# A change to a kernel

A Trainium2 kernel in raw Bass. Each change is traced through the code before it is run; then its result is given, and at the end why.

## The inputs

From the reference program:

~~~python
kernel_name = 'mk_gnn_preln_d4_gnn_r8_35d8ca'
~~~

The reference program's inputs, by name, type and shape:

~~~text
x: float32 [12500, 64]
src: int32 [212500]
dst: int32 [212500]
edge_attr_32: float32 [212500, 32]
L0_gnn_Wh: float32 [4, 64, 64]
L0_gnn_weight: float32 [256, 64]
L1_gnn_W: float32 [64, 128]
L1_gnn_b: float32 [64]
L2_gnn_W1: float32 [64, 128]
L2_gnn_as1: float32 [8, 16]
L2_gnn_ad1: float32 [8, 16]
L2_gnn_b1: float32 [128]
L2_gnn_W2: float32 [128, 128]
L2_gnn_as2: float32 [8, 16]
L2_gnn_ad2: float32 [8, 16]
L2_gnn_b2: float32 [128]
L2_gnn_W3: float32 [128, 64]
L2_gnn_as3: float32 [1, 64]
L2_gnn_ad3: float32 [1, 64]
L2_gnn_b3: float32 [64]
L2_gnn_Wp: float32 [64, 64]
L2_gnn_bp: float32 [64]
L3_gnn_u: float32 [64]
L3_gnn_W1a: float32 [96, 128]
L3_gnn_b1a: float32 [128]
L3_gnn_W1b: float32 [128, 128]
L3_gnn_b1b: float32 [128]
L3_gnn_W1c: float32 [128, 64]
L3_gnn_b1c: float32 [64]
L3_gnn_W2a: float32 [129, 128]
L3_gnn_b2a: float32 [128]
L3_gnn_W2b: float32 [128, 64]
L3_gnn_b2b: float32 [64]
~~~

## The kernel

This version passes the check below. Parts that the changes do not touch are left out, as marked.

~~~python
from contextlib import ExitStack
import numpy as np
import concourse.bass as bass
from concourse import mybir
F32 = mybir.dt.float32
BF16 = mybir.dt.bfloat16
I32 = mybir.dt.int32
ALU = mybir.AluOpType
ACT = mybir.ActivationFunctionType
AX = mybir.AxisListType
P = 128
N = 12500
E = 212500
D = 64
DE = 32
NT = -(-N // P)
NP = NT * P
GT = 16
GROUP = GT * P
NG = -(-E // (4 * GROUP)) * 4
IT = NG // 2
T = NG * GT
EP = T * P
TB = T // P
HEADS, CH = 8, 16
# ... lines 26 to 30 left out
QT = 4
QUADS = GT // QT
BANK = 512
CHUNK = NT // 7
CHUNKS = [slice(t, t + CHUNK) for t in range(0, NT, CHUNK)]
G4 = range(4)
B2 = range(2)
# ... lines 38 to 40 left out
class Tally:
    def __init__(self, ph, name, per_turn=0, inc=1, ahead=0):
        self.sem, self.per_turn, self.inc, self.ahead = ph.sem(name), per_turn, inc, ahead
    def at(self, it, n):
        return it * (self.per_turn * self.inc) + (n * self.inc + self.ahead)
# ... lines 46 to 57 left out
    def sb(self, name, shape, dt=F32):
        return self.stack.enter_context(self.nc.sbuf_tensor(f"{self.name}_{name}", shape, dt))
    def ps(self, name, shape, dt=F32):
        return self.stack.enter_context(self.nc.psum_tensor(f"{self.name}_{name}", shape, dt))
    def sem(self, name):
        s = self.nc.alloc_semaphore(f"{self.name}_{name}")
        self.sems.append(s)
        return s
# ... lines 66 to 88 left out
def scatter(e, table, index, rows, bound=None):
# ... lines 90 to 124 left out
class Kernel:
# ... lines 126 to 128 left out
    def sb(self, name, shape, dt=F32):
        return self.top.enter_context(self.nc.sbuf_tensor(name, shape, dt))
    def dram(self, name, shape, dt=F32):
        return self.nc.dram_tensor(name, shape, dt, kind="Internal").ap()
    def constants(self):
        self.x = self.sb("x", [P, NT, D])
        self.feat = self.sb("feat", [P, NT, 2 * D])
        self.ident = self.sb("ident", [P, P])
# ... lines 137 to 139 left out
        self.iota_part = self.sb("iota_part", [P, 1])
# ... lines 141 to 153 left out
        ph = Phase(self.nc, "const")
# ... lines 155 to 174 left out
        ph.run(gpsimd=gpsimd, vector=vector)
    def destinations(self, ph, known):
# ... lines 177 to 183 left out
        ps, off_ps = both[:, 0:P], both[:, P:P + 1]
        loaded = [Tally(ph, f"d_loaded{k}", 1, 16) for k in B2]
        ints = Tally(ph, "d_ints", 4)
        split = Tally(ph, "d_split", 2, ahead=2)
# ... lines 188 to 239 left out
    def first_pass(self, table, out, last):
        ph = Phase(self.nc, "e0")
        U = len(G4) * QUADS
        source, out_v = by_group(self.pairs_d), by_group(out)
        ends_v = last.rearrange("a (g t) c -> g a t c", t=GT)
        rows = self.edge_rows
        key = [ph.sb(f"key{k}", [P, GT]) for k in G4]
        got = [ph.sb(f"got{k}", [P, GT, D]) for k in G4]
        equal = [ph.sb(f"equal{k}", [P, GT, P]) for k in B2]
# ... lines 249 to 259 left out
        turns = ph.sem("turns")
# ... lines 261 to 263 left out
        dist = [ph.sb(f"dist{k}", [P, QT, P], BF16) for k in B2]
# ... lines 265 to 268 left out
        split = Tally(ph, "split", len(G4), ahead=len(G4))
# ... lines 270 to 277 left out
        equal_v = by_group(self.equal_d)
# ... lines 279 to 311 left out
        def at(q):
            return q // QUADS, slice((q % QUADS) * QT, (q % QUADS + 1) * QT)
        def sync(e):
            def clear(g, v, zeros):
                to = v.rearrange("(g p r) c -> g p (r c)", g=NG, p=P)
# ... lines 317 to 456 left out
        def scalar(e):
            def hot_rows(it, q):
# ... lines 459 to 461 left out
                for i in range(QT):
                    t = tiles.start + i
                    e.activation(dist[q % 2][:, i, :], self.iota_free[:, :], ACT.Abs, scale=-1.0,
                                 bias=part_f[k % 2][:, 1, 1, t:t + 1]).then_inc(dist_made.sem, 1)
                e.wait_ge(dist_made.sem, dist_made.at(it, (q + 1) * QT))
                e.wait_ge(counted.sem, counted.at(it, q - 1))
                e.activation(hot[q % 2][:, 1, 1, :, :], dist[q % 2][:, :, :], ACT.Relu, scale=-1.0,
                             bias=one[:, :]).then_inc(hots_a.sem, 1)
# ... lines 470 to 551 left out
        ph.run(sync=sync, gpsimd=gpsimd, vector=vector, scalar=scalar, tensor=tensor)
    def sort(self):
        ph = Phase(self.nc, "sort0")
# ... lines 555 to 558 left out
        num = [ph.sb(f"num{k}", [P, 3, 2, GT]) for k in B2]
# ... lines 560 to 562 left out
        junk = [ph.sb(f"junk{k}", [P, 2, P]) for k in B2]
# ... lines 564 to 569 left out
        dist = [ph.sb(f"dist{k}", [P, P]) for k in B2]
        ps_bc = [ph.ps(f"ps_bc{k}", [P, BANK]) for k in B2]
        ps_hi = [ph.ps(f"ps_hi{k}", [P, BANK]) for k in B2]
        ps_look = [ph.ps(f"ps_look{k}", [P, BANK]) for k in B2]
        ps_table = ph.ps("ps_table", [P, BANK])
        U = 2 * GT
        loaded = [Tally(ph, f"loaded{k}", 1, 48) for k in B2]
        ints = Tally(ph, "ints", 4)
        split = Tally(ph, "split", 2)
        filled = Tally(ph, "filled", 2, ahead=2)
        bcast = Tally(ph, "bcast", U)
        bc_read = Tally(ph, "bc_read", U, ahead=2)
        bc_seen = Tally(ph, "bc_seen", U, ahead=2)
# ... lines 583 to 590 left out
        moved = [Tally(ph, f"moved{k}", 1, GT * 32, ahead=16) for k in B2]
        first, table0, ready, turns = (ph.sem(k) for k in ("first", "table0", "ready", "turns"))
# ... lines 593 to 605 left out
        def vector(e):
# ... lines 607 to 610 left out
            e.memset(one[:, :], 1.0).then_inc(ready, 1)
            def values(it, s):
                k, t = divmod(s, GT)
# ... lines 614 to 616 left out
                e.tensor_tensor_reduce(out=junk[s % 2][:, 1, :], in0=ps_look[s % 2][:, 0:P], in1=hot[s % 2][:, 1, :],
                                       scale=1.0, scalar=0.0, op0=ALU.mult, op1=ALU.add,
                                       accum_out=base[k][:, t:t + 1]).then_inc(look_read.sem, 1)
            def place(it, k):
                e.wait_ge(look_read.sem, look_read.at(it, (k + 1) * GT))
                e.wait_ge(moved[k].sem, moved[k].at(it, 0))
# ... lines 623 to 626 left out
                e.tensor_scalar(tmp[k][:, 1], pos[k][:, :], 7, GT - 1, ALU.logical_shift_right, ALU.bitwise_and).then_inc(numbers.sem, 1)
# ... lines 628 to 631 left out
            with e.Fori(0, IT) as it:
                for k in B2:
                    e.wait_ge(loaded[k].sem, loaded[k].at(it, 1))
                    e.tensor_scalar(part[k][:, 0], raw[k][:, :, :], 7, None, ALU.logical_shift_right).then_inc(ints.sem, 1)
                    e.tensor_scalar(part[k][:, 1], raw[k][:, :, :], P - 1, None, ALU.bitwise_and).then_inc(ints.sem, 1)
                    e.wait_ge(ints.sem, ints.at(it, 2 * k + 2))
                    e.tensor_copy(num[k][:, 0:2], part[k][:, :, :, :])
                    e.tensor_copy(num[k][:, 2], raw[k][:, :, :]).then_inc(split.sem, 1)
                    e.wait_ge(split.sem, split.at(it, k + 1))
                    e.wait_ge(moved[k].sem, moved[k].at(it, 0))
                    e.tensor_copy(pair[k][:, :, 0], raw[k][:, 0, :])
                    e.tensor_copy(pair[k][:, :, 1], raw[k][:, 1, :]).then_inc(filled.sem, 1)
                    for t in range(GT):
                        s = k * GT + t
                        e.wait_ge(bcast.sem, bcast.at(it, s + 1))
                        e.wait_ge(bc_read.sem, bc_read.at(it, s - 1))
                        e.scalar_tensor_tensor(junk[s % 2][:, 0, :], ps_bc[s % 2][:, 0:P], num[k][:, 2, 0, t:t + 1], self.below[:, :],
                                               ALU.is_equal, ALU.mult, accum_out=rank[k][:, t:t + 1]).then_inc(bc_read.sem, 1)
                        e.wait_ge(updated.sem, updated.at(it, s - 1))
                        e.wait_ge(look_read.sem, look_read.at(it, s - 1))
                        for a in B2:
                            last = e.tensor_scalar(hot[s % 2][:, a, :], self.iota_free[:, :],
                                                   num[k][:, a, 0, t:t + 1], None, ALU.is_equal)
# ... lines 655 to 660 left out
        def tensor(e):
# ... lines 662 to 665 left out
            e.matmul(ps_table[:, 0:P], self.ident[:, :], self.start_pos[:, 0, :], start=True, stop=True).then_inc(first, 1)
            def spread(it, s):
                k, t = divmod(s, GT)
                if t == 0:
                    e.wait_ge(split.sem, split.at(it, k + 1))
                e.wait_ge(bc_read.sem, bc_read.at(it, s - 1))
                e.wait_ge(bc_seen.sem, bc_seen.at(it, s - 1))
                e.transpose(ps_hi[s % 2][:, 0:P], num[k][:, 0, 0, t:t + 1].to_broadcast([P, P]), self.ident[:, :])
                e.transpose(ps_bc[s % 2][:, 0:P], num[k][:, 2, 0, t:t + 1].to_broadcast([P, P]), self.ident[:, :]).then_inc(bcast.sem, 1)
            with e.Fori(0, IT) as it:
                for s in range(U):
# ... lines 677 to 686 left out
                    e.matmul(ps_look[s % 2][:, 0:P], hot_t[s % 2][:, :], table[s % 2][:, :], start=True, stop=True).then_inc(looked.sem, 1)
        def scalar(e):
            e.sem_inc(bc_seen.sem, bc_seen.ahead)
            e.sem_inc(hotted_t.sem, hotted_t.ahead)
            e.wait_ge(first, 1)
            e.activation(table[0][:, :], ps_table[:, 0:P], ACT.Copy).then_inc(table0, 1)
            e.wait_ge(table0, 1)
            e.sem_inc(tabled.sem, tabled.ahead)
            e.wait_ge(ready, 1)
            def distance(it, s):
                e.wait_ge(bcast.sem, bcast.at(it, s + 1))
                e.wait_ge(hotted_t.sem, hotted_t.at(it, s - 1))
                e.activation(dist[s % 2][:, :], ps_hi[s % 2][:, 0:P], ACT.Abs, scale=-1.0, bias=self.iota_part[:, :]).then_inc(bc_seen.sem, 1)
            def one_hot_t(it, s):
                e.wait_ge(bc_seen.sem, bc_seen.at(it, s + 1))
                e.wait_ge(looked.sem, looked.at(it, s - 1))
                e.activation(hot_t[s % 2][:, :], dist[s % 2][:, :], ACT.Relu, scale=-1.0, bias=one[:, :]).then_inc(hotted_t.sem, 1)
            with e.Fori(0, IT) as it:
                for s in range(U):
# ... lines 706 to 711 left out
                    e.activation(table[(s + 1) % 2][:, :], ps_table[:, 0:P], ACT.Copy).then_inc(tabled.sem, 1)
                    if (s + 1) % GT:
                        one_hot_t(it, s + 1)
        def gpsimd(e):
            e.wait_ge(self.attr_copied, 16)
            for k in B2:
                e.dma_start(ph.prime(), self.ident[0:16, 0:1]).then_inc(moved[k].sem, 16)
            with e.Fori(0, IT) as it:
                for k in B2:
                    e.wait_ge(filled.sem, filled.at(it, k + 1))
                    e.wait_ge(placed.sem, placed.at(it, k + 1))
                    e.sem_inc(turns, 1)
                    for t in range(GT):
                        if t and t % QT == 0:
                            e.wait_ge(look_read.sem, look_read.at(it, (k + 1) * GT + t - 2 * QT))
                            e.sem_inc(turns, 1)
                        scatter(e, self.pairs_d, dest[k][:, t:t + 1], pair[k][:, t, :]).then_inc(moved[k].sem, 16)
                        scatter(e, self.attr_d, dest[k][:, t:t + 1], attr[k][:, t, :]).then_inc(moved[k].sem, 16)
            for k in B2:
                e.wait_ge(moved[k].sem, moved[k].at(0, IT))
        ph.run(sync=sync, vector=vector, tensor=tensor, scalar=scalar, gpsimd=gpsimd, when=self.unsorted)
    def sort_rows(self):
# ... lines 734 to 770 stand in the diff
        hotted_lo = Tally(ph, "hotted_lo", U)
        looked = Tally(ph, "looked", U, ahead=4)
# ... lines 773 to 784 stand in the diff
            return k, range(i * QT, (i + 1) * QT)
        def stepped(e, *parts):
            far = max(reach for reach, part in parts)
            def step(it, s, end=None):
                for reach, part in parts:
                    if s + reach >= 0 and (end is None or s + reach < end):
                        part(e, it, s + reach)
            for s in range(-far, 0):
                step(0, s)
            with e.Fori(0, TURNS - 1) as it:
                for s in range(U):
# ... lines 796 to 810 stand in the diff
            e.tensor_scalar(part[k % 2][:, 0], of, 7, None, ALU.logical_shift_right).then_inc(ints.sem, 1)
            e.tensor_scalar(part[k % 2][:, 1], of, P - 1, None, ALU.bitwise_and).then_inc(ints.sem, 1)
            e.wait_ge(ints.sem, ints.at(it, 2 * k + 2))
            e.tensor_copy(num[b][:, 0:2], part[k % 2][:, :, :])
            e.tensor_copy(num[b][:, 2], of).then_inc(split.sem, 1)
        def next_numbered(e, it, q):
            if q % QUADS == 0:
                numbered(e, it, q // QUADS)
        def dve_hot(e, it, q):
            k, tiles = at(q)
            e.wait_ge(split.sem, split.at(it, k + 1))
            e.wait_ge(updated.sem, updated.at(it, q - 3))
            e.wait_ge(look_read.sem, look_read.at(it, q - 3))
            for t in tiles:
                last = e.tensor_scalar(hot_lo[q % 4][:, t % QT, :], self.iota_free[:, :], num[k % n4][:, 1, t:t + 1], None, ALU.is_equal)
# ... lines 826 to 838 stand in the diff
            e.wait_ge(hotted_lo.sem, hotted_lo.at(it, q + 1))
            e.wait_ge(look_read.sem, look_read.at(it, q))
            for t in tiles:
                last = e.tensor_tensor_reduce(out=junk_l[t % QT][:, :], in0=ps_look[q % 2][:, t % QT, :], in1=hot_lo[q % 4][:, t % QT, :],
                                              scale=1.0, scalar=0.0, op0=ALU.mult, op1=ALU.add, accum_out=base[k][:, t:t + 1])
# ... lines 844 to 849 stand in the diff
            e.wait_ge(moved[k].sem, moved[k].at(it, 0))
            e.tensor_tensor(p, base[k][:, :], rank[k][:, :], ALU.add).then_inc(numbers.sem, 1)
            e.tensor_copy(rows[k][:, :, 0], num[k][:, 2])
            e.wait_ge(numbers.sem, numbers.at(it, 5 * k + 1))
            e.tensor_scalar(d, p, 0x7FFFFFFF ^ (GROUP - 1), None, ALU.bitwise_and).then_inc(numbers.sem, 1)
            e.tensor_scalar(t0, p, P - 1, 4, ALU.bitwise_and, ALU.logical_shift_left).then_inc(numbers.sem, 1)
            e.tensor_scalar(t1, p, 7, GT - 1, ALU.logical_shift_right, ALU.bitwise_and).then_inc(numbers.sem, 1)
            e.wait_ge(numbers.sem, numbers.at(it, 5 * k + 4))
            e.tensor_tensor(d, d, t0, ALU.bitwise_or).then_inc(numbers.sem, 1)
            e.wait_ge(numbers.sem, numbers.at(it, 5 * k + 5))
# ... lines 860 to 882 stand in the diff
            e.wait_ge(hotted_hi.sem, hotted_hi.at(it, q + 1))
            for i in range(QT):
                last = e.matmul(ps_table[:, 0:P], hot_hi[q % 4][:, i, :], hot_lo[q % 4][:, i, :], start=False, stop=True,
                                skip_group_check=True)
            last.then_inc(updated.sem, 1)
        def pe_look(e, it, q):
            e.wait_ge(tabled.sem, tabled.at(it, q))
            e.wait_ge(hotted_t.sem, hotted_t.at(it, q + 1))
            e.wait_ge(look_read.sem, look_read.at(it, q - 1))
            for i in range(QT):
# ... lines 893 to 915 stand in the diff
            for t in tiles:
                e.activation(dist_h[q % 2][:, t % QT, :], self.iota_free[:, :], ACT.Abs, scale=-1.0,
                             bias=num[k % n4][:, 0, t:t + 1]).then_inc(dist_made.sem, 1)
            e.wait_ge(dist_made.sem, dist_made.at(it, (q + 1) * QT))
# ... lines 920 to 928 stand in the diff
            e.wait_ge(updated.sem, updated.at(it, q + 1))
# ... lines 930 to 958 stand in the diff
                        e.wait_ge(look_read.sem, look_read.at(it, (k + 1) * QUADS + t // QT - 2))
                        e.sem_inc(turns, 1)
                    scatter(e, self.sorted_rows, dest[k][:, t:t + 1], rows[k][:, t, :]).then_inc(moved[k].sem, 16)
                if tiles < GT:
                    e.dma_start(by_group(self.sorted_rows)[it * n4 + k, :, tiles:, :], rows[k][:, tiles:, :]).then_inc(tail_moved, 16)
# ... lines 964 to 968 left out
            for k in G4:
                e.wait_ge(moved[k].sem, moved[k].at(0, TURNS) - 16 * (GT - REAL[k]))
            e.wait_ge(tail_moved, 16 * sum(tiles < GT for tiles in REAL))
            spread.end(e)
        ph.run(sync=sync, vector=vector, tensor=tensor, scalar=scalar, gpsimd=gpsimd)
        self.own_kept.stack.close()
    def carried_pass(self, values, out, last):
        ph = Phase(self.nc, "e1")
        tiles_in = TileValues(self, ph, 1, self.table_p3, values)
        keys = TileKeys(self, ph, 1, by_group(self.sorted_rows), F32)
        group_f = ph.sb("group_f", [NG, GT])
        group_in, group_known = ph.sem("group_in"), ph.sem("group_known")
        n4 = len(G4)
        U = n4 * QUADS
        CUTS = 8
        rows_v, values_v, out_v = by_group(self.sorted_rows), by_group(values), by_group(out)
        ends_v = last.rearrange("a (g t) c -> g a t c", t=GT)
        rows = [ph.sb(f"rows{k}", [P, GT, 1 + D]) for k in G4]
        value = [ph.sb(f"value{k}", [P, GT, 3 * D], BF16) for k in G4]
        equal = [ph.sb(f"equal{k}", [P, QT, P], BF16) for k in range(U)]
# ... lines 989 to 992 left out
        ps_fill = [ph.ps(f"ps_fill{k}", [P, QT, P]) for k in B2]
# ... lines 994 to 998 left out
        fills = Tally(ph, "fills", U, ahead=U)
# ... lines 1000 to 1008 left out
        def place(q):
            k, i = divmod(q, QUADS)
            return k % n4, slice(i * QT, (i + 1) * QT), k // n4
        def stepped(e, *parts):
            def step(it, s, end=None):
                for reach, part in parts:
                    if s + reach >= 0 and (end is None or s + reach < end):
                        part(it, s + reach)
            for s in range(-max(reach for reach, part in parts), 0):
                step(0, s)
            with e.Fori(0, TURNS - 1) as it:
                for s in range(U):
                    step(it, s)
            for s in range(U):
                step(TURNS - 1, s, U)
        def sync(e):
            e.dma_start(group_f[:, :], rows_v[:, 0, :, 0]).then_inc(group_in, 16)
            tiles_in.sync(e)
            def load(it, k):
                g = bass.ds(it * n4 + k, 1)
                e.wait_ge(fills.sem, fills.at(it, (k + 1) * QUADS - U))
                e.dma_start(value[k][:, :, :], values_v[g, :, :, :].rearrange("g p t c -> (g p) t c")).then_inc(loaded[k].sem, 16)
                e.wait_ge(less_even.sem, less_even.at(it, ((k + 1) * QUADS - U) // 2))
                e.wait_ge(cut_1.sem, cut_1.at(it, (k + 1) * QUADS - U))
                e.dma_start(rows[k][:, :, :], rows_v[g, :, :, :].rearrange("g p t c -> (g p) t c")).then_inc(loaded[k].sem, 16)
# ... lines 1034 to 1050 left out
        def tensor(e):
            def spread_keys(it, q):
# ... lines 1053 to 1056 left out
                for i in range(QT):
                    last_i = e.transpose(ps_key[q % 4][:, i, :], rows[k][:, tiles.start + i, 0:1].to_broadcast([P, P]), self.ident[:, :])
                last_i.then_inc(spread.sem, 1)
            def spread_rows(it, q):
# ... lines 1061 to 1063 left out
                for i in range(QT):
                    for a in range(3):
                        last_i = e.matmul(ps_fill[q % 2][:, i, 0:D], equal[q % U][:, i, :], value[k][:, tiles.start + i, a * D:(a + 1) * D],
                                          start=a == 0, stop=a == 2)
                last_i.then_inc(fills.sem, 1)
            def sums(it, q):
                e.wait_ge(cut_3.sem, cut_3.at(it, q + 1))
                e.wait_ge(copied.sem, copied.at(it, q - 1))
                for i in range(QT):
                    for a in range(3):
                        last_i = e.matmul(ps_sum[q % 2][:, i, 0:D], equal[q % U][:, i, :], cut[q % CUTS][:, a, i, :],
                                          start=a == 0, stop=a == 2)
                last_i.then_inc(summed.sem, 1)
            e.sem_inc(fills.sem, fills.ahead)
            e.sem_inc(summed.sem, summed.ahead)
            stepped(e, (8, spread_keys), (6, spread_rows), (0, sums))
# ... lines 1080 to 1139 left out
        ph.run(sync=sync, tensor=tensor, vector=vector, scalar=scalar, gpsimd=gpsimd)
    def gat_pass(self, name, table, out, last, values, heads, ch):
        ph = Phase(self.nc, name)
        n4 = len(G4)
        U = n4 * QUADS
        HF = heads * ch
        FG, FO = HF + heads, HF + 2 * heads
        source = by_group(self.pairs_d)
# ... lines 1148 to 1151 left out
        rows = self.edge_rows
        got = [ph.sb(f"got{k}", [P, GT, FG]) for k in G4]
        equal = [ph.sb(f"equal{k}", [P, QT, P]) for k in G4]
# ... lines 1155 to 1165 left out
        turns = ph.sem("turns")
        value = [ph.sb(f"value{k}", [P, GT, HEADS]) for k in G4]
        values_v = by_group(values)
# ... lines 1169 to 1201 left out
        carried = Tally(ph, "carried", 3)
# ... lines 1203 to 1218 left out
        equal_v = by_group(self.equal_d)
        brought = [Tally(ph, f"brought{k}", 1, 16) for k in G4]
# ... lines 1221 to 1242 left out
        def at(q):
            return q // QUADS, slice((q % QUADS) * QT, (q % QUADS + 1) * QT)
        def quad(k, i):
            return k * QUADS + i
        def by_tile(a):
# ... lines 1248 to 1495 left out
        def dve_join(e, it, b):
            to = ends[0][b]
# ... lines 1498 to 1505 left out
        def dve_merge(e, it, b):
            to = ends[0][b]
# ... lines 1508 to 1601 left out
        ph.run(sync=sync, gpsimd=gpsimd, tensor=tensor, vector=vector, scalar=scalar)
    def attr_pass(self, name, table, out, last, weights, own_weights):
        ph = Phase(self.nc, name)
        n4, H = len(G4), 2 * D
        U = n4 * QUADS
        source, out_v, attrs_v, equal_v = (by_group(a) for a in (self.pairs_d, out, self.attr_d, self.equal_d))
# ... lines 1608 to 1615 left out
        rows = self.edge_rows
# ... lines 1617 to 1619 left out
        equal = [ph.sb(f"equal{k}", [P, GT, P]) for k in B2]
# ... lines 1621 to 1626 left out
        brought = [Tally(ph, f"brought{k}", 1, 32) for k in G4]
# ... lines 1628 to 1631 left out
        first = Tally(ph, "first", U, ahead=U)
# ... lines 1633 to 1638 left out
        turns = ph.sem("turns")
        def at(q):
            k, i = divmod(q, QUADS)
            return k, slice(i * QT, (i + 1) * QT)
# ... lines 1643 to 1816 left out
        ph.run(sync=sync, gpsimd=gpsimd, tensor=tensor, vector=vector, scalar=scalar)
    def finish_sums(self, name, s, out, last, FO, heads=0):
        HF = FO - 2 * heads
        ph = Phase(self.nc, name)
        rows = ph.sb("rows", [P, TB, FO])
# ... lines 1822 to 1824 left out
        ps = [ph.ps(f"ps{k}", [P, QT, P]) for k in range(8)]
# ... lines 1826 to 1830 left out
        if heads:
            H = slice(0, heads)
            ch = HF // heads
            m_t, s_t, scale, decay, neg = (ph.sb(k, [heads, T]) for k in ("m_t", "s_t", "scale", "decay", "neg"))
# ... lines 1835 to 1964 left out
        ph.run(sync=sync, gpsimd=gpsimd if heads else None, tensor=tensor, vector=vector, scalar=scalar)
    def block0(self):
        ins = self.ins
        table0 = self.dram("table0", (NP, D))
# ... lines 1969 to 1977 left out
        ph = Phase(self.nc, "b0a")
# ... lines 1979 to 1982 left out
        line = [ph.sb(f"line{k}", [P, T], I32) for k in B2]
# ... lines 1984 to 1995 left out
        def turn(j, v):
            first = CHUNKS[j].start // 2 + QT * v
# ... lines 1998 to 2104 left out
        ph.run(sync=sync, gpsimd=gpsimd, tensor=tensor, vector=vector, scalar=scalar)
        ph = Phase(self.nc, "b0b")
# ... lines 2107 to 2176 left out
        ph.run(sync=sync, gpsimd=gpsimd, tensor=tensor, vector=vector, scalar=scalar)
# ... lines 2178 to 2180 left out
        last = self.dram("last0", (2, T, D))
# ... lines 2182 to 2189 left out
        ph = Phase(self.nc, "b0c")
        agg, ex = ph.sb("agg", [P, NT, D]), ph.sb("ex", [P, CHUNK, D])
        w = ph.sb("w", [D, 2, D])
        bias = ph.sb("bias", [P, D])
# ... lines 2194 to 2272 left out
        ph.run(sync=sync, gpsimd=gpsimd, tensor=tensor, vector=vector, scalar=scalar)
# ... lines 2274 to 2277 left out
        out, last = self.dram("out1", (EP + T, D)), self.dram("last1", (2, T, D))
# ... lines 2279 to 2281 left out
        ph = Phase(self.nc, "b1c")
# ... lines 2283 to 2324 left out
        ph.run(sync=sync, gpsimd=gpsimd, tensor=tensor, vector=vector, scalar=scalar)
        self.gat_tables = opened.table, opened.own
    def gat_layer(self, n, heads, ch, table, own):
        HF = heads * ch
        FG, FO = HF + heads, HF + 2 * heads
        out, last = self.dram(f"gat_out{n}", (EP + T, FO)), self.dram(f"gat_last{n}", (2, len(G4) * GT + T, FO))
        self.gat_pass(f"eg{n}", table, out, last, self.values2, heads, ch)
        return out
    def gat_next(self, n, heads, ch, tables, out, next_heads, next_ch, after=None):
# ... lines 2334 to 2336 left out
        ph = Phase(self.nc, f"g{n}c")
# ... lines 2338 to 2377 left out
        ph.run(sync=sync, gpsimd=gpsimd, tensor=tensor, vector=vector, scalar=scalar)
# ... lines 2379 to 2383 left out
        for n, heads, ch, after in ((1, HEADS, CH, None), (2, 1, D, ins["L2_gnn_Wp"])):
# ... lines 2385 to 2401 left out
        ph = Phase(self.nc, "g3c")
# ... lines 2403 to 2520 left out
        ph.run(sync=sync, gpsimd=close.collect.gpsimd, tensor=tensor, vector=vector, scalar=scalar)
        out, last = self.dram("out3", (EP + T, H)), self.dram("last3", (2, T, H))
        self.attr_pass("e3", table, out, last, (w_attr, bias_a, w_mid, b_rows, one_rows), (w_own, w_right, w_left, w_c_t, w_join, bias_e))
        self.finish_sums("f3", 0, out, last, H)
        ph = Phase(self.nc, "b3c")
# ... lines 2526 to 2553 left out
        ph.run(sync=sync, gpsimd=collect.gpsimd, tensor=tensor, vector=vector, scalar=scalar)
        kept.stack.close()
class Linear:
    def __init__(self, kn, ph, src, weight, cols, steps, ready=None):
        self.src, self.weight, self.cols, self.steps, self.ready, self.ident = src, weight, cols, steps, ready, kn.ident
# ... lines 2559 to 2602 left out
    def __init__(self, kn, ph, name, src, weight, cols, steps, ready, bufs=(2, 2), keep=None, keep_as=ACT.Copy):
        self.keep_as = keep_as
        self.src, self.weight, self.steps, self.ready, self.ident = src, weight, steps, ready, kn.ident
# ... lines 2606 to 2671 left out
    def __init__(self, kn, ph, h=None):
# ... lines 2673 to 2744 left out
        self.c, self.calls, self.turns = Count(), Count(), Count()
# ... lines 2746 to 2760 left out
        self.top, self.ea, self.eb, self.sb = (ph.sb(f"mg_{k}", [P, n, heads]) for k in ("m", "a", "b", "s"))
        self.f = ph.sb("mg_f", [P, n, heads * ch])
        self.ve, self.below, self.exped = (ph.sem(f"mg_{k}") for k in ("ve", "below", "exped"))
        self.c, self.calls, self.turns = Count(), Count(), Count()
    def vector(self, e, to, acc, s, m, rows_in=None):
# ... lines 2766 to 2768 left out
        top, ea, eb, sb, f = self.top[:, :, :], self.ea[:, :, :], self.eb[:, :, :], self.sb[:, :, :], self.f[:, :, :]
# ... lines 2770 to 2794 left out
class GatClose:
    def __init__(self, kn, ph, heads, ch, table, own, out, bias_row, ring=2):
        self.kn, self.heads, self.ch, self.HF, self.table, self.own, self.ring = kn, heads, ch, heads * ch, table, own, ring
        HF, FG, FO = self.HF, self.HF + heads, self.HF + 2 * heads
# ... lines 2799 to 2803 left out
        self.bias = ph.sb("bias", [P, HF])
# ... lines 2805 to 2847 left out
class Collect:
    def __init__(self, kn, ph, to, s, out, m_from=None):
        self.to, self.end_row, self.out = to, kn.end_row[:, s, :], out
        FO = to.shape[2]
        self.parts = [(slice(0, FO), 0.0)] if m_from is None else [(slice(0, m_from), 0.0), (slice(m_from, FO), -BIG)]
# ... lines 2853 to 2867 left out
    def __init__(self, kn, ph, s, rows, values, name="rows"):
        self.rows, self.values, self.start_row = rows, values, kn.start_row[:, s, :]
# ... lines 2870 to 2891 left out
        self.to, self.table, self.ints = kn.links[:, s, :], table, dt is I32
        self.by_tile, self.last = ph.sb("key_by_tile", [NG, GT], dt), ph.sb("key_last", [P, T], dt)
# ... lines 2894 to 2911 left out
    def __init__(self, kn, ph, n, heads, ch, K, hid, ready, ring=None, after=None):
        self.ins, self.n, self.heads, self.HF, self.K, self.hid, self.ring, self.after = kn.ins, n, heads, heads * ch, K, hid, ring, after
# ... lines 2914 to 2925 left out
        self.tiles = TileValues(kn, ph, 0, self.own, kn.values2)
# ... lines 2927 to 3015 left out
        line = np.concatenate([a.pop(k), pad])
# ... lines 3017 to 3032 left out
~~~

## The check

Each version is built for the chip and then run in the instruction-level simulator with its race detector on. The run must end, and the outputs must be finite and agree with the reference within bounds. A version can fail by a data race, a semaphore race, a deadlock, NaN or inf, wrong values, a read of memory that it has not written, or a refusal by the build. The simulator fills memory that was never written with NaN and refuses most reads of bytes that still belong to an earlier tile. The race detector takes semaphore waits and drains, with what follows from them, as order. Queue order serves between TensorE's matmuls and transposes, except in the row-tile case below; on another engine it does not order a compute instruction's write after an earlier compute instruction's read, whatever the distance. It also counts as data races, when nothing orders them, two engines on one PSUM bank and 32-partition quadrant, reads included; two matmuls from different row tiles of one tiling mode into one bank and quadrant; and two Pool instructions in which different Q7 cores both read or both write the same 16 partitions, the cores being counted from each operand's start partition. A wait on an engine's compute instruction covers its earlier compute instructions. Most reads of SBUF or PSUM bytes last written under another tensor's name are refused, padding included.

## Change 1, to the kernel above

~~~diff
--- before.py
+++ after.py
@@ -734,37 +734,43 @@
         ph = Phase(self.nc, "sort1")
         n4 = len(G4)
         U = n4 * QUADS
-        OCT = GT // 2
+        TG = P // GT
+        BLOCKS = NG // TG
         source, equal_v, values_v = by_group(self.pairs_d), by_group(self.equal_d), by_group(self.values_q)
         raw = [ph.sb(f"raw{k}", [P, GT, 2], I32) for k in G4]
         part = [ph.sb(f"part{k}", [P, 2, GT], I32) for k in B2]
         num = [ph.sb(f"num{k}", [P, 3, GT]) for k in G4]
-        equal = [ph.sb(f"equal{k}", [P, GT, P], BF16) for k in G4]
-        value = [ph.sb(f"value{k}", [P, GT, 3 * D], BF16) for k in G4]
+        equal = [ph.sb(f"equal{k}", [P, GT, P], BF16) for k in B2]
+        value = [ph.sb(f"value{k}", [P, GT, 3 * D], BF16) for k in B2]
         rows = [ph.sb(f"rows{k}", [P, GT, 1 + D]) for k in G4]
-        hot_hi = [self.feat[:, k * QT:(k + 1) * QT, 0:D].bitcast(BF16) for k in G4]
-        hot_lo = [ph.sb(f"hot_lo{k}", [P, QT, P], BF16) for k in G4]
+        spare = [self.feat[:, k * QT:(k + 1) * QT, 0:D].bitcast(BF16) for k in range(4 * n4)]
+        hot_hi, hot_lo, junk, dist, dist_h = spare[0:4], spare[4:8], spare[8:12], spare[12:14], spare[14:16]
         hot_t = [ph.sb(f"hot_t{k}", [P, QT, P]) for k in G4]
         table = [ph.sb(f"table{k}", [P, P]) for k in G4]
-        before = ph.sb("before", [P, QT, P])
-        junk = [ph.sb(f"junk{k}", [P, QT, P], BF16) for k in G4]
+        key_line = [ph.sb(f"key_line{k}", [P, GT, P]) for k in B2]
+        high_line = [ph.sb(f"high_line{k}", [P, GT, P], BF16) for k in B2]
+        keys_d, highs_d = self.dram("src_lines", (T, P)), self.dram("src_high_lines", (T, P), BF16)
+        block_raw = [ph.sb(f"block_raw{k}", [P, TG, GT, 2], I32) for k in B2]
+        block_high = [ph.sb(f"block_high{k}", [P, TG, GT], I32) for k in B2]
+        block_num = [ph.sb(f"block_num{k}", [P, 2, TG * GT]) for k in B2]
+        turned_key = [ph.sb(f"turned_key{k}", [P, P]) for k in B2]
+        turned_high = [ph.sb(f"turned_high{k}", [P, P], BF16) for k in B2]
         junk_l = [ph.sb(f"junk_l{k}", [P, P]) for k in G4]
         rank, base = ([ph.sb(f"{name}{k}", [P, GT]) for k in G4] for name in ("rank", "base"))
         pos, dest = ([ph.sb(f"{name}{k}", [P, GT], I32) for k in G4] for name in ("pos", "dest"))
         tmp = [ph.sb(f"tmp{k}", [P, 2, GT], I32) for k in B2]
         one = ph.sb("one", [P, 1])
-        dist = [ph.sb(f"dist{k}", [P, QT, P], BF16) for k in B2]
-        dist_h = [ph.sb(f"dist_h{k}", [P, QT, P], BF16) for k in B2]
-        ps_bc, ps_hi, ps_look = ([ph.ps(f"{name}{k}", [P, QT, P]) for k in B2] for name in ("ps_bc", "ps_hi", "ps_look"))
+        ps_look = [ph.ps(f"ps_look{k}", [P, QT, P]) for k in B2]
         ps_table = ph.ps("ps_table", [P, BANK])
-        ps_fill = ph.ps("ps_fill", [P, OCT, D])
+        ps_fill = [ph.ps(f"ps_fill{k}", [P, QT, 4 * D]) for k in B2]
+        before = ph.ps("before", [P, QT, P])
         loaded = [Tally(ph, f"loaded{k}", 1, 16) for k in G4]
-        brought = [Tally(ph, f"brought{k}", 1, 32) for k in G4]
+        brought = [Tally(ph, f"brought{k}", 2, 32) for k in B2]
         ints = Tally(ph, "ints", 2 * n4)
         split = Tally(ph, "split", n4, ahead=n4)
-        bcast = Tally(ph, "bcast", U)
-        bc_read = Tally(ph, "bc_read", U, ahead=2)
-        bc_seen = Tally(ph, "bc_seen", U, ahead=2)
+        lines_in = [Tally(ph, f"lines_in{k}", 2, 32) for k in B2]
+        ranked = Tally(ph, "ranked", U, ahead=2 * QUADS)
+        high_read = Tally(ph, "high_read", U, ahead=2 * QUADS)
         hotted_t = Tally(ph, "hotted_t", U)
         dist_made = Tally(ph, "dist_made", U * QT)
         hotted_hi = Tally(ph, "hotted_hi", U)
@@ -773,12 +779,17 @@
         look_read = Tally(ph, "look_read", U, ahead=4)
         updated = Tally(ph, "updated", U, ahead=4)
         tabled = Tally(ph, "tabled", U, ahead=1)
-        fills = Tally(ph, "fills", 2 * n4, ahead=2 * n4)
-        carried = Tally(ph, "carried", 2 * n4, ahead=1)
+        fills = Tally(ph, "fills", U, ahead=U)
+        third_copied = Tally(ph, "third_copied", U)
+        two_added = Tally(ph, "two_added", U)
+        carried = Tally(ph, "carried", U, ahead=2)
+        block_shifted, block_made, block_up, block_down = (ph.sem(k) for k in ("block_shifted", "block_made", "block_up", "block_down"))
+        block_in, lines_out = ([ph.sem(f"{name}{k}") for k in B2] for name in ("block_in", "lines_out"))
         numbers = Tally(ph, "numbers", 5 * n4)
         placed = Tally(ph, "placed", n4)
         moved = [Tally(ph, f"moved{k}", 1, GT * 16, ahead=16) for k in G4]
-        first, table0, ready, turns, tail_moved = (ph.sem(k) for k in ("first", "table0", "ready", "turns", "tail_moved"))
+        first, table0, ready, turns, tail_moved, line_turns = (
+            ph.sem(k) for k in ("first", "table0", "ready", "turns", "tail_moved", "line_turns"))
         spread = SpreadStarts(self, ph, 1, self.own_rows, self.values1, "own")
         def at(q):
             k, i = divmod(q, QUADS)
@@ -796,15 +807,61 @@
                     step(it, s)
             for s in range(U):
                 step(TURNS - 1, s, U)
+        def block_load(e, b):
+            e.dma_start(block_raw[b % 2][:, :, :, :].rearrange("p g t c -> p g (t c)"),
+                        source[b * TG:(b + 1) * TG, :, :, :].rearrange("g p t c -> p g (t c)")).then_inc(block_in[b % 2], 16)
+        def block_store(e, b):
+            e.wait_ge(block_down, 2 * (b + 1))
+            e.dma_start(keys_d[b * P:(b + 1) * P, :], turned_key[b % 2][:, :]).then_inc(lines_out[b % 2], 16)
+            e.dma_start(highs_d[b * P:(b + 1) * P, :], turned_high[b % 2][:, :]).then_inc(lines_out[b % 2], 16)
+        def block_numbers(e, b):
+            e.wait_ge(block_in[b % 2], 16 * (b // 2 + 1))
+            e.tensor_scalar(block_high[b % 2][:, :, :], block_raw[b % 2][:, :, :, 1], 7, None, ALU.logical_shift_right).then_inc(block_shifted, 1)
+            if b >= 2:
+                e.wait_ge(block_up, b - 1)
+            by_tile = block_num[b % 2][:, :, :].rearrange("p a (g t) -> p a g t", t=GT)
+            e.tensor_copy(by_tile[:, 0], block_raw[b % 2][:, :, :, 1]).then_inc(block_made, 1)
+            e.wait_ge(block_shifted, b + 1)
+            e.tensor_copy(by_tile[:, 1], block_high[b % 2][:, :, :]).then_inc(block_made, 1)
+        def block_turn(e, b):
+            e.wait_ge(block_made, 2 * (b + 1))
+            if b >= 2:
+                e.wait_ge(block_down, 2 * (b - 1))
+            for a in B2:
+                last = e.transpose(ps_look[b % 2][:, a, :], block_num[b % 2][:, a, :], self.ident[:, :])
+            last.then_inc(block_up, 1)
+        def block_copy(e, b):
+            e.wait_ge(block_up, b + 1)
+            if b >= 2:
+                e.wait_ge(lines_out[b % 2], 32 * (b // 2))
+            e.activation(turned_key[b % 2][:, :], ps_look[b % 2][:, 0, :], ACT.Copy).then_inc(block_down, 1)
+            e.activation(turned_high[b % 2][:, :], ps_look[b % 2][:, 1, :], ACT.Copy).then_inc(block_down, 1)
+        def line(a, g):
+            return a.rearrange("(g t) p -> g (t p)", t=GT)[g, :].to_broadcast([P, GT * P])
         def sync(e):
+            for b in B2:
+                block_load(e, b)
+            for b in range(BLOCKS):
+                block_store(e, b)
+                if b + 2 < BLOCKS:
+                    e.wait_ge(block_made, 2 * (b + 1))
+                    block_load(e, b + 2)
+            for b in range(BLOCKS - 2, BLOCKS):
+                e.wait_ge(lines_out[b % 2], 32 * (b // 2 + 1))
             with e.Fori(0, TURNS) as it:
                 for k in G4:
                     g = bass.ds(it * n4 + k, 1)
                     e.wait_ge(split.sem, split.at(it, k + 1 - n4))
                     e.dma_start(raw[k][:, :, :], source[g, :, :, :].rearrange("g p t c -> (g p) t c")).then_inc(loaded[k].sem, 16)
-                    e.wait_ge(fills.sem, fills.at(it, (k + 1 - n4) * 2))
-                    e.dma_start(equal[k][:, :, :], equal_v[g, :, :, :].rearrange("g p t c -> (g p) t c")).then_inc(brought[k].sem, 16)
-                    e.dma_start(value[k][:, :, :], values_v[g, :, :, :].rearrange("g p t c -> (g p) t c")).then_inc(brought[k].sem, 16)
+                    e.wait_ge(ranked.sem, ranked.at(it, (k - 1) * QUADS))
+                    e.sem_inc(line_turns, 1)
+                    e.dma_start(key_line[k % 2][:, :, :].rearrange("p t e -> p (t e)"), line(keys_d, g)).then_inc(lines_in[k % 2].sem, 16)
+                    e.wait_ge(high_read.sem, high_read.at(it, (k - 1) * QUADS))
+                    e.sem_inc(line_turns, 1)
+                    e.dma_start(high_line[k % 2][:, :, :].rearrange("p t e -> p (t e)"), line(highs_d, g)).then_inc(lines_in[k % 2].sem, 16)
+                    e.wait_ge(fills.sem, fills.at(it, (k - 1) * QUADS))
+                    e.dma_start(equal[k % 2][:, :, :], equal_v[g, :, :, :].rearrange("g p t c -> (g p) t c")).then_inc(brought[k % 2].sem, 16)
+                    e.dma_start(value[k % 2][:, :, :], values_v[g, :, :, :].rearrange("g p t c -> (g p) t c")).then_inc(brought[k % 2].sem, 16)
         def numbered(e, it, k):
             b, of = k % n4, raw[k % n4][:, :, 1]
             e.wait_ge(loaded[b].sem, loaded[b].at(it, 1 + k // n4))
@@ -826,13 +883,13 @@
             last.then_inc(hotted_lo.sem, 1)
         def dve_rank(e, it, q):
             k, tiles = at(q)
-            e.wait_ge(bcast.sem, bcast.at(it, q + 1))
-            e.wait_ge(bc_read.sem, bc_read.at(it, q))
+            e.wait_ge(lines_in[k % 2].sem, lines_in[k % 2].at(it, k // 2 + 1))
+            e.wait_ge(ranked.sem, ranked.at(it, q))
             for t in tiles:
                 n = t % QT + 1
-                last = e.scalar_tensor_tensor(junk[n - 1][:, 0:n, :], ps_bc[q % 2][:, 0:n, :], num[k % n4][:, 2, t:t + 1],
+                last = e.scalar_tensor_tensor(junk[n - 1][:, 0:n, :], key_line[k % 2][:, tiles.start:t + 1, :], num[k % n4][:, 2, t:t + 1],
                                               before[:, QT - n:QT, :], ALU.is_equal, ALU.mult, accum_out=rank[k % n4][:, t:t + 1])
-            last.then_inc(bc_read.sem, 1)
+            last.then_inc(ranked.sem, 1)
         def dve_base(e, it, q):
             k, tiles = at(q)
             e.wait_ge(looked.sem, looked.at(it, q + 1))
@@ -844,6 +901,14 @@
             last.then_inc(look_read.sem, 1)
             if q % QUADS == QUADS - 1:
                 place(e, it, k)
+        def dve_carry(e, it, q):
+            k, tiles = at(q)
+            b, parts = k % n4, ps_fill[q % 2]
+            to = rows[b][:, tiles.start:tiles.stop, 1:]
+            e.wait_ge(third_copied.sem, third_copied.at(it, q + 1))
+            e.tensor_tensor(to, to, parts[:, :, D:2 * D], ALU.add).then_inc(two_added.sem, 1)
+            e.wait_ge(two_added.sem, two_added.at(it, q + 1))
+            e.tensor_tensor(to, to, parts[:, :, 0:D], ALU.add).then_inc(carried.sem, 1)
         def place(e, it, k):
             d, p, (t0, t1) = dest[k][:, :], pos[k][:, :], (tmp[k % 2][:, 0], tmp[k % 2][:, 1])
             e.wait_ge(look_read.sem, look_read.at(it, (k + 1) * QUADS))
@@ -860,23 +925,17 @@
             e.tensor_tensor(d, d, t1, ALU.bitwise_or).then_inc(placed.sem, 1)
         def vector(e):
             e.sem_inc(split.sem, split.ahead)
-            e.sem_inc(bc_read.sem, bc_read.ahead)
+            e.sem_inc(ranked.sem, ranked.ahead)
             e.sem_inc(look_read.sem, look_read.ahead)
+            e.sem_inc(carried.sem, carried.ahead)
             e.memset(one[:, :], 1.0).then_inc(ready, 1)
             e.memset(before[:, 0:QT - 1, :], 1.0).then_inc(ready, 1)
             e.tensor_copy(before[:, QT - 1, :], self.below[:, :]).then_inc(ready, 1)
             e.wait_ge(ready, 3)
-            stepped(e, (4, next_numbered), (3, dve_hot), (2, dve_rank), (0, dve_base))
+            for b in range(BLOCKS):
+                block_numbers(e, b)
+            stepped(e, (4, next_numbered), (3, dve_hot), (2, dve_rank), (1, dve_carry), (0, dve_base))
             e.sem_inc(look_read.sem, QUADS)
-        def pe_spread(e, it, q):
-            k, tiles = at(q)
-            e.wait_ge(split.sem, split.at(it, k + 1))
-            e.wait_ge(bc_read.sem, bc_read.at(it, q - 1))
-            e.wait_ge(bc_seen.sem, bc_seen.at(it, q - 1))
-            for a, ps in ((0, ps_hi), (2, ps_bc)):
-                for t in tiles:
-                    last = e.transpose(ps[q % 2][:, t % QT, :], num[k % n4][:, a, t:t + 1].to_broadcast([P, P]), self.ident[:, :])
-            last.then_inc(bcast.sem, 1)
         def pe_update(e, it, q):
             e.wait_ge(tabled.sem, tabled.at(it, q))
             e.wait_ge(hotted_lo.sem, hotted_lo.at(it, q + 1))
@@ -893,23 +952,21 @@
                 last = e.matmul(ps_look[q % 2][:, i, :], hot_t[q % 4][:, i, :], table[q % 4][:, :], start=True, stop=True)
             last.then_inc(looked.sem, 1)
         def pe_carry(e, it, q):
-            o, odd = divmod(q, 2)
-            if odd:
-                k = o // 2
-                e.wait_ge(brought[k].sem, brought[k].at(it, 1))
-                e.wait_ge(carried.sem, carried.at(it, o))
-                for i in range(OCT):
-                    t = (o % 2) * OCT + i
-                    for a in range(3):
-                        last = e.matmul(ps_fill[:, i, :], equal[k][:, t, :], value[k][:, t, a * D:(a + 1) * D],
-                                        start=a == 0, stop=a == 2)
-                last.then_inc(fills.sem, 1)
+            k, tiles = at(q)
+            e.wait_ge(brought[k % 2].sem, brought[k % 2].at(it, k // 2 + 1))
+            e.wait_ge(carried.sem, carried.at(it, q - 1))
+            for t in tiles:
+                last = e.matmul(ps_fill[q % 2][:, t % QT, 0:3 * D], equal[k % 2][:, t, :], value[k % 2][:, t, :], start=True, stop=True)
+            last.then_inc(fills.sem, 1)
         def tensor(e):
             e.sem_inc(looked.sem, looked.ahead)
             e.sem_inc(updated.sem, updated.ahead)
             e.sem_inc(fills.sem, fills.ahead)
             e.matmul(ps_table[:, 0:P], self.ident[:, :], self.start_pos[:, 1, :], start=True, stop=True).then_inc(first, 1)
-            stepped(e, (3, pe_spread), (2, pe_update), (1, pe_look), (0, pe_carry))
+            for b in range(BLOCKS):
+                block_turn(e, b)
+            e.wait_ge(block_down, 2 * BLOCKS)
+            stepped(e, (2, pe_update), (1, pe_look), (1, pe_carry))
         def act_hot(e, it, q):
             k, tiles = at(q)
             e.wait_ge(split.sem, split.at(it, k + 1))
@@ -920,9 +977,11 @@
             e.wait_ge(updated.sem, updated.at(it, q - 3))
             e.activation(hot_hi[q % 4][:, :, :], dist_h[q % 2][:, :, :], ACT.Relu, scale=-1.0, bias=one[:, :]).then_inc(hotted_hi.sem, 1)
         def act_hot_t(e, it, q):
-            e.wait_ge(bcast.sem, bcast.at(it, q + 1))
-            e.activation(dist[q % 2][:, :, :], ps_hi[q % 2][:, :, :], ACT.Abs, scale=-1.0, bias=self.iota_part[:, :]).then_inc(bc_seen.sem, 1)
-            e.wait_ge(bc_seen.sem, bc_seen.at(it, q + 1))
+            k, tiles = at(q)
+            e.wait_ge(lines_in[k % 2].sem, lines_in[k % 2].at(it, k // 2 + 1))
+            e.activation(dist[q % 2][:, :, :], high_line[k % 2][:, tiles.start:tiles.stop, :], ACT.Abs, scale=-1.0,
+                         bias=self.iota_part[:, :]).then_inc(high_read.sem, 1)
+            e.wait_ge(high_read.sem, high_read.at(it, q + 1))
             e.wait_ge(looked.sem, looked.at(it, q - 3))
             e.activation(hot_t[q % 4][:, :, :], dist[q % 2][:, :, :], ACT.Relu, scale=-1.0, bias=one[:, :]).then_inc(hotted_t.sem, 1)
         def act_table(e, it, q):
@@ -930,29 +989,29 @@
             e.wait_ge(looked.sem, looked.at(it, q - 2))
             e.activation(table[(q + 1) % 4][:, :], ps_table[:, 0:P], ACT.Copy).then_inc(tabled.sem, 1)
         def act_carry(e, it, q):
-            o, odd = divmod(q, 2)
-            if odd:
-                k, i = divmod(o, 2)
-                e.wait_ge(fills.sem, fills.at(it, o + 1))
-                if i == 0:
-                    e.wait_ge(moved[k].sem, moved[k].at(it, 0))
-                e.activation(rows[k][:, i * OCT:(i + 1) * OCT, 1:], ps_fill[:, :, :], ACT.Copy).then_inc(carried.sem, 1)
+            k, tiles = at(q)
+            b = k % n4
+            e.wait_ge(fills.sem, fills.at(it, q + 1))
+            if q % QUADS == 0:
+                e.wait_ge(moved[b].sem, moved[b].at(it, k // n4))
+            e.activation(rows[b][:, tiles.start:tiles.stop, 1:], ps_fill[q % 2][:, :, 2 * D:3 * D], ACT.Copy).then_inc(third_copied.sem, 1)
         def scalar(e):
-            e.sem_inc(bc_seen.sem, bc_seen.ahead)
-            e.sem_inc(carried.sem, carried.ahead)
+            e.sem_inc(high_read.sem, high_read.ahead)
             e.wait_ge(first, 1)
             e.activation(table[0][:, :], ps_table[:, 0:P], ACT.Copy).then_inc(table0, 1)
             e.wait_ge(table0, 1)
             e.sem_inc(tabled.sem, tabled.ahead)
             e.wait_ge(ready, 3)
-            stepped(e, (3, act_hot), (3, act_hot_t), (2, act_table), (0, act_carry))
+            for b in range(BLOCKS):
+                block_copy(e, b)
+            stepped(e, (3, act_hot), (3, act_hot_t), (2, act_table), (1, act_carry))
         def gpsimd(e):
             for k in G4:
                 e.dma_start(ph.prime(), self.ident[0:16, 0:1]).then_inc(moved[k].sem, 16)
             spread.gpsimd(e, lambda e, j: None)
             def group(it, k, tiles):
                 e.wait_ge(placed.sem, placed.at(it, k + 1))
-                e.wait_ge(carried.sem, carried.at(it, (k + 1) * 2))
+                e.wait_ge(carried.sem, carried.at(it, (k + 1) * QUADS))
                 e.sem_inc(turns, 1)
                 for t in range(tiles):
                     if t and t % QT == 0:
~~~

### Trace

**Step 1, the hunks in order.**
- Buffers: `equal` and `value` drop to two. `hot_lo, junk, dist, dist_h` become slices of `self.feat`, as `hot_hi` already was. `before` moves to PSUM and `ps_bc`/`ps_hi` go. `ps_fill` becomes two `[P, QT, 4 * D]`. `key_line`, `high_line`, `block_*`, `turned_*` and DRAM `keys_d`, `highs_d` are new.
- Semaphores: `lines_in`, `ranked`, `high_read`, `third_copied`, `two_added`, `block_*`, `lines_out`, `line_turns` are new. `brought`, `fills` and `carried` are rescaled.
- A block prologue on sync, vector, tensor and scalar writes transposed key lines to DRAM.
- Sync loads two lines per group.
- `dve_rank` and `act_hot_t` read the lines instead of PSUM. `pe_spread` is removed.
- The carry is split: PE makes three thirds, ACT copies one, DVE adds two (`dve_carry`).
- The gpsimd wait on `carried` is rescaled.

**Step 2, sizes.** 212500/8192 rounds up to 26, so NG=104, TG=8, BLOCKS=13, T=1664=13*128. `keys_d` is covered exactly.
PSUM banks: `ps_look` 2, `ps_table` 1, `ps_fill` 2x4096 B = 4, `before` 1, for a total of 8. The old set was also 8 (2+2+2+1+1).
SBUF bytes removed: 8192+12288+4096+2048+4096+4096 = 34816. Added: 16384+8192+2048+1024+2048+1024+512 = 31232. The phase shrinks by 3584 B.

**Step 3, `spare`.** Sixteen slices of 4 tiles reach tile 64 of NT=98. Each `0:D` in fp32 bitcasts to 128 BF16, giving `[P, 4, 128]`, and the slices are disjoint. Is live data in tiles 16 to 63 destroyed? The old `hot_hi` already overwrote columns 0:D of tiles 0 to 15. A live node array would span all tiles, so that half is most likely dead. The lines that would prove it are left out.

**Step 4, block prologue, values.** `block_num[:, 0]` holds the key and `[:, 1]` holds key>>7, with column g*16+t. The fp32 transpose puts row g*16+t against edge p, so `keys_d[b*P + g*16 + t, p]` is the key. `line` then takes 16 rows of group g as (t p), matching `key_line`'s (t e). High parts of real nodes are at most 97 and exact in BF16.

**Step 5, block prologue, ordering.** Does `block_high[b % 2]` get overwritten while block b-2's copy reads it, since the `block_up` wait comes later? The write follows `block_in`. That load was issued after sync's `e.wait_ge(block_made, 2 * (b + 1))` for b-2, which covers both copies. For b=2 this is `block_made` 2, and the overwrite is ordered.
`block_num` at b=2 waits `block_up` 1, so block 0 is turned. The same-engine read waits `block_shifted` b+1.
`ps_look` at b=2 waits `block_down` 2, so both copies of block 0 are done; the other parity is another bank.
`turned_*` at b=2 waits `lines_out[0]` 32, and at b=12 it waits 192 (six stores of 32). The final waits are 192 for parity 1 (blocks 1..11) and 224 for parity 0. The DRAM lines have landed before the main loop reads them.
PE waits `block_down` 26 before `pe_look` reuses `ps_look`.

**Step 6, line loads.** `ranked.at(it, (k-1)*QUADS)` is 16it+4k+4. With `ahead=8` that means groups through k-2 are ranked. At k=0 and 1 the values are 4 and 8, met by the initial 8. `high_read` has the same arithmetic. Only DVE reads `key_line` and only ACT reads `high_line`, so each guard watches its sole reader.
Could the later key load satisfy ACT's wait on the shared `lines_in` early? That load starts only after DVE ranked group k-2, and DVE had waited for the full 32, both DMAs included. The earlier count is already complete by then. At q=16, k=4 gives `lines_in[0].at(it,3)` = 64it+96, the first group of the next turn.

**Step 7, removed waits.** `pe_spread` took `bcast`, `bc_read` and `bc_seen` along.
`dist[q%2]`: Relu(q-2) reads before Abs(q) writes. The previous call's `high_read.at(it, q+1)` covers Abs(q-1) and everything before it, Relu(q-2) included.
`junk`: `ranked.at(it, q)` covers the prior rank.
`hot_t` keeps its `looked` q-3 wait. `num` read by rank was awaited by `dve_hot` through `split`, one reach earlier.

**Step 8, `before` in PSUM.** It is fp32, written by VectorE memset and tensor_copy, awaited with `ready` 3, and read by VectorE only. The instruction has a single PSUM tensor input, since `key_line` is SBUF. The Trainium skill's PSUM page permits one such input. The slice `QT-n:QT` still pairs ones with earlier tiles and `below` with tile t.

**Step 9, carry.** Matmul outputs start at 0, 1024, 2048 and 3072 B and take 768 B each, so none crosses a bank. Each is a complete `start=True` product; a later start clears bits, not data.
PE for q waits `carried` q+1, meaning carries through q-2 with ahead 2. ACT copies after `fills`. DVE adds after `third_copied`, then waits on `two_added` itself. ACT and DVE therefore never touch one `ps_fill` together, and PE rewrites it only after both.
`rows[b]` reuse: ACT waits `moved[b].at(it, k//n4)`. At q=16 that is `moved[0].at(it,1)`, all of group (it,0). The DVE adds follow ACT. GpSimd waits `carried` 4(k+1)+2, exactly the group's last add. Adding the thirds in another order stays fp32.
`equal`/`value` reuse: `fills` 16it+16+4(k-1) means groups through k-2 filled. `brought` has two turns of 32, and k//2+1 fits.

**Step 10, deadlock.** Vector step s needs ACT's copy s+1 from ACT step s. That needs PE fills s+1 from PE step s. PE step s needs ACT hots and the table from step s-1, vector base s-1 and carry s-1, all from earlier vector steps. ACT's table s+2 needs PE update s+2, issued before PE's look and carry in the same step.
Raw(k), needed at vector step 4k-4, sits behind line and fill loads of k-1, which need only group k-3. ACT's `moved` wait looks a whole turn back, while GpSimd needs at most base 4k+4. No cycle appears.

**Step 11, operands.** The partition broadcast from a DRAM row repeats a source, which a DMA may do. Destination runs are contiguous. The DMAs do not cast: fp32 to fp32, BF16 to BF16. Ten more semaphores are used net; the full total cannot be formed.

**Step 12, weighing.** No fault was found. The riskiest new access is the `key_line`/`high_line` double buffer on one shared semaphore, closed by the `ranked` and `high_read` waits before each reload. What remains open is liveness of `feat` and the builder's treatment of `to_broadcast` on a one-row dynamic slice. The forecast is that the version passes.

Verdict before the run: it passes the check (chance of passing: 82 in 100).

### Result

The version passed the check. It also gave the right result on a Trainium2 chip.

## Why change 1 passed

A near version failed with a semaphore race:

~~~text
SemaphoreRace: DVE (I-10499) waits for semaphore $125 sort1_block_in >= 16, which can be met by SP (I-7965) (incremented it to 16) and also by SP (I-7966) (incremented it to 32): on hardware the wait may pass after either.
~~~

From that version to this one (the hunks that bear on the fault; one other is left out):

~~~diff
--- before.py
+++ after.py
@@ -784,10 +784,11 @@
         two_added = Tally(ph, "two_added", U)
         carried = Tally(ph, "carried", U, ahead=2)
-        block_in, block_shifted, block_made, block_up, block_down, lines_out = (
-            ph.sem(k) for k in ("block_in", "block_shifted", "block_made", "block_up", "block_down", "lines_out"))
+        block_shifted, block_made, block_up, block_down = (ph.sem(k) for k in ("block_shifted", "block_made", "block_up", "block_down"))
+        block_in, lines_out = ([ph.sem(f"{name}{k}") for k in B2] for name in ("block_in", "lines_out"))
         numbers = Tally(ph, "numbers", 5 * n4)
         placed = Tally(ph, "placed", n4)
         moved = [Tally(ph, f"moved{k}", 1, GT * 16, ahead=16) for k in G4]
-        first, table0, ready, turns, tail_moved = (ph.sem(k) for k in ("first", "table0", "ready", "turns", "tail_moved"))
+        first, table0, ready, turns, tail_moved, line_turns = (
+            ph.sem(k) for k in ("first", "table0", "ready", "turns", "tail_moved", "line_turns"))
         spread = SpreadStarts(self, ph, 1, self.own_rows, self.values1, "own")
         def at(q):
@@ -809,11 +810,11 @@
         def block_load(e, b):
             e.dma_start(block_raw[b % 2][:, :, :, :].rearrange("p g t c -> p g (t c)"),
-                        source[b * TG:(b + 1) * TG, :, :, :].rearrange("g p t c -> p g (t c)")).then_inc(block_in, 16)
+                        source[b * TG:(b + 1) * TG, :, :, :].rearrange("g p t c -> p g (t c)")).then_inc(block_in[b % 2], 16)
         def block_store(e, b):
             e.wait_ge(block_down, 2 * (b + 1))
-            e.dma_start(keys_d[b * P:(b + 1) * P, :], turned_key[b % 2][:, :]).then_inc(lines_out, 16)
-            e.dma_start(highs_d[b * P:(b + 1) * P, :], turned_high[b % 2][:, :]).then_inc(lines_out, 16)
+            e.dma_start(keys_d[b * P:(b + 1) * P, :], turned_key[b % 2][:, :]).then_inc(lines_out[b % 2], 16)
+            e.dma_start(highs_d[b * P:(b + 1) * P, :], turned_high[b % 2][:, :]).then_inc(lines_out[b % 2], 16)
         def block_numbers(e, b):
-            e.wait_ge(block_in, 16 * (b + 1))
+            e.wait_ge(block_in[b % 2], 16 * (b // 2 + 1))
             e.tensor_scalar(block_high[b % 2][:, :, :], block_raw[b % 2][:, :, :, 1], 7, None, ALU.logical_shift_right).then_inc(block_shifted, 1)
             if b >= 2:
@@ -833,5 +834,5 @@
             e.wait_ge(block_up, b + 1)
             if b >= 2:
-                e.wait_ge(lines_out, 32 * (b - 1))
+                e.wait_ge(lines_out[b % 2], 32 * (b // 2))
             e.activation(turned_key[b % 2][:, :], ps_look[b % 2][:, 0, :], ACT.Copy).then_inc(block_down, 1)
             e.activation(turned_high[b % 2][:, :], ps_look[b % 2][:, 1, :], ACT.Copy).then_inc(block_down, 1)
@@ -846,5 +847,6 @@
                     e.wait_ge(block_made, 2 * (b + 1))
                     block_load(e, b + 2)
-            e.wait_ge(lines_out, 32 * BLOCKS)
+            for b in range(BLOCKS - 2, BLOCKS):
+                e.wait_ge(lines_out[b % 2], 32 * (b // 2 + 1))
             with e.Fori(0, TURNS) as it:
                 for k in G4:
~~~

The easiest place to break was the block prologue. Sync starts with `for b in B2: block_load(e, b)`, so two loads are in flight. In the near version both incremented one `block_in`. DVE's first wait, 16, could be met by either SP load, exactly as the message says. The loads of blocks 0 and 1 are likely the pair.

Here `then_inc(block_in[b % 2], 16)` and `e.wait_ge(block_in[b % 2], 16 * (b // 2 + 1))` give each buffer its own count. Load b+2 shares block b's semaphore but is issued only after `e.wait_ge(block_made, 2 * (b + 1))`. Those increments follow DVE's wait for block b, so only one load per semaphore is pending. For block 2 the count is 32, from loads 0 and 2.

`lines_out[b % 2]` works alike. ACT's copy of block b waits `32 * (b // 2)`, all earlier stores of that parity, before `block_down` releases the next pair. The last waits are 192 for parity 1 and 224 for parity 0.

The deciding rule comes from the message. The Trainium skill's DMA page gives the chip's side: two DMAs in flight on one semaphore can fill the count early, so one semaphore per in-flight slot is needed. The near version has no chip run shown.

The trace in hindsight. The forecast was right. Step 5 closed the buffer reuse: `block_made` 2 before block 2's load, `lines_out` 192 and 224 at the end. It did not ask whether two loads could meet one `block_in` wait, the fault of the near version, though the `block_made` line it quoted closes that only together with the split of `block_in` by parity: the near version had the same line and still failed. Step 6 asked that question only for `lines_in` and closed it with DVE's wait for the full 32. Step 12 therefore named the line buffers as the riskiest access and passed over `block_in`. Step 3 rested on left-out lines and a guess that `feat` is dead; the passing run settles that for the tested inputs, and also the `to_broadcast` doubt and the semaphore total. The recounted sums, eight PSUM banks and 3584 B less SBUF, hold.

To carry over. When a double-buffered DMA prologue is added, check for each wait whether a DMA on the same semaphore that the wait does not count can be in flight; give each slot its own semaphore and issue its next DMA only behind something that follows the wait or the increments that the wait counts.
